# A change to a kernel

A Trainium2 kernel in Tile for eight cores. Each change is traced through the code before it is run; then its result is given, and at the end why.

## The inputs

From the reference program:

~~~python
kernel_name = 'mk_adj_preln_d4_adj_64_1405c8'
~~~

The reference program's inputs, by name, type and shape, before any split over the cores:

~~~text
x: bfloat16 [8, 2048, 64]
adj: bfloat16 [2048, 2048]
L0_gnn_embedding: bfloat16 [2048, 16]
L0_gnn_weight: bfloat16 [16, 3, 64, 64]
L0_gnn_bias: bfloat16 [16, 64]
L1_gnn_intervention_value: bfloat16 [1, 64]
L1_gnn_W1: bfloat16 [64, 128]
L1_gnn_b1: bfloat16 [64]
L1_gnn_W2: bfloat16 [64, 64]
L1_gnn_b2: bfloat16 [64]
L2_gnn_w_nl: bfloat16 [64, 2]
L2_gnn_b_nl: bfloat16 [64]
L2_gnn_w_out: bfloat16 [64, 64]
L2_gnn_b_out: bfloat16 [64]
L3_gnn_a: bfloat16 [128, 1]
~~~

## The kernel

This version passes the check below.

~~~python
from concourse import mybir
from concourse.masks import make_identity
BF = mybir.dt.bfloat16
F32 = mybir.dt.float32
A = mybir.AluOpType
AF = mybir.ActivationFunctionType
NT = 16
def input_shard_spec():
    return {"x": (("core_a", "core_b", "hbm"), None, None)}
def kernel(tc, ins, outs):
    nc = tc.nc
    out = outs[0]
    V, S, P, G = nc.vector, nc.scalar, nc.tensor, nc.gpsimd
    adj = ins["adj"]
    with (
        tc.sbuf_pool(name="cst", bufs=1) as cp,
        tc.sbuf_pool(name="work", bufs=1) as wp,
        tc.psum_pool(name="ps", bufs=1) as pp,
    ):
        S.preload_act_table_set("natural_log_exp_and_others")
        adj_cm = tc.sbuf_pool(name="adjp", bufs=1, side="right")
        ap_ = adj_cm.__enter__()
        xs = cp.tile([128, NT, 64], BF, name="xs")
        emb = cp.tile([128, NT, 16], BF, name="emb")
        nc.sync.dma_start(out=emb[:], in_=ins["L0_gnn_embedding"][:, :].rearrange("(t p) d -> p t d", p=128))
        nc.sync.dma_start(out=xs[:], in_=ins["x"][0].rearrange("(t p) c -> p t c", p=128))
        GROUPS = (2, 2, 4, 4, 2, 2)
        atg, where = [], []
        for g, sz in enumerate(GROUPS):
            atg.append(ap_.tile([128, NT, sz * 128], BF, name=f"at{g}"))
            where += [(g, i) for i in range(sz)]
        def at(n, m):
            g, i = where[n]
            return atg[g][:, m, 128 * i:128 * i + 128]
        def load_adj(g):
            n0 = sum(GROUPS[:g])
            nc.sync.dma_start_transpose(out=atg[g][:], in_=adj[n0 * 128:(n0 + GROUPS[g]) * 128, :])
        w0 = cp.tile([128, 3, 8, 64], BF, name="w0")
        wv = ins["L0_gnn_weight"][:, :, :, :].rearrange("(q t) k i o -> t k i q o", t=2)
        def load_w0(k):
            for d2 in range(2):
                nc.sync.dma_start(out=w0[64 * d2:64 * d2 + 64, k], in_=wv[d2, k])
        def ld(dst, src):
            G.dma_start(out=dst, in_=src)
        bias0 = cp.tile([16, 64], BF, name="bias0")
        load_adj(0)
        load_w0(0)
        load_adj(1)
        load_w0(1)
        for g in range(2, 6):
            load_adj(g)
        load_w0(2)
        ident = cp.tile([128, 128], BF, name="ident")
        make_identity(nc, ident[:])
        ld(bias0[:], ins["L0_gnn_bias"][:, :])
        def small_loads():
            w1 = cp.tile([64, 128], BF, name="w1")
            ld(w1[:], ins["L1_gnn_W1"][:, :])
            w2 = cp.tile([64, 64], BF, name="w2")
            ld(w2[:], ins["L1_gnn_W2"][:, :])
            b1r = cp.tile([1, 64], BF, name="b1r")
            ld(b1r[:], ins["L1_gnn_b1"][None, :])
            b2r = cp.tile([1, 64], BF, name="b2r")
            ld(b2r[:], ins["L1_gnn_b2"][None, :])
            b2c = cp.tile([64, 1], BF, name="b2c")
            ld(b2c[:], ins["L1_gnn_b2"][:, None])
            iv = cp.tile([1, 64], BF, name="iv")
            ld(iv[:], ins["L1_gnn_intervention_value"][:, :])
            return w1, w2, b1r, b2r, b2c, iv
        def small_loads2():
            wnl = cp.tile([128, 2], BF, name="wnl")
            bnl = cp.tile([64, 1], BF, name="bnl")
            wout = cp.tile([64, 64], BF, name="wout")
            boutr = cp.tile([1, 64], BF, name="boutr")
            ld(wnl[0:64], ins["L2_gnn_w_nl"][:, :])
            ld(wnl[64:128], ins["L2_gnn_w_nl"][:, :])
            ld(bnl[:], ins["L2_gnn_b_nl"][:, None])
            ld(wout[:], ins["L2_gnn_w_out"][:, :])
            ld(boutr[:], ins["L2_gnn_b_out"][None, :])
            a1d = cp.tile([128, 1], BF, name="a1d")
            a2d = cp.tile([128, 1], BF, name="a2d")
            av = ins["L3_gnn_a"]
            for h in range(2):
                ld(a1d[64 * h:64 * h + 64], av[0:64, :])
                ld(a2d[64 * h:64 * h + 64], av[64:128, :])
            arow = wp.tile([128, 128], BF, name="arow", tag="xc", bufs=3)
            ld(arow[:], av[:, :].rearrange("c o -> o c").partition_broadcast(128))
            return wnl, bnl, wout, boutr, a1d, a2d, arow
        safe = cp.tile([128, 1], F32, name="safe")
        unsafe = cp.tile([1, 1], mybir.dt.int32, name="unsafe")
        def check_bound():
            a2 = wp.tile([128, 128], F32, name="a2", tag="sq", bufs=2)
            G.tensor_tensor(a2[:], arow[:], arow[:], A.mult)
            n2 = wp.tile([128, 1], F32, name="n2", tag="ss", bufs=3)
            V.tensor_reduce(n2[:], a2[:], mybir.AxisListType.X, A.add)
            V.tensor_scalar(safe[:], n2[:], 12.5, None, A.is_le)
            V.tensor_scalar(unsafe[:], safe[0:1, :], -1.0, 1.0, A.mult, A.add)
        nhid = cp.tile([128, 128], BF, name="nhid")
        eps = cp.tile([128, 1], F32, name="eps")
        V.memset(eps[:], 1e-5)
        ones = cp.tile([1, 128], BF, name="ones")
        V.memset(ones[:], 1.0)
        onesc = cp.tile([128, 128], BF, name="onesc")
        V.memset(onesc[:], 1.0)
        def ln_stats(src3, n, key, E=None):
            E = E or V
            st = wp.tile([128, n, 6], F32, name=f"st{key}", tag="st", bufs=3)
            for t in range(n):
                V.bn_stats(st[:, t, :], src3[:, t, :])
            m2 = wp.tile([128, n], F32, name=f"m2{key}", tag="m2", bufs=3)
            dd = wp.tile([128, n], F32, name=f"dd{key}", tag="dd", bufs=3)
            vv = wp.tile([128, n], F32, name=f"vv{key}", tag="vv", bufs=3)
            E.tensor_tensor(dd[:], st[:, :, 1], st[:, :, 4], A.subtract)
            E.tensor_tensor(vv[:], st[:, :, 2], st[:, :, 5], A.add)
            if E is V:
                E.tensor_tensor(dd[:], dd[:], dd[:], A.mult)
                E.scalar_tensor_tensor(vv[:], dd[:], 16.0, vv[:], A.mult, A.add)
            else:
                E.tensor_scalar(dd[:], dd[:], 4.0, None, A.mult)
                E.tensor_tensor(dd[:], dd[:], dd[:], A.mult)
                E.tensor_tensor(vv[:], vv[:], dd[:], A.add)
            E.tensor_tensor(m2[:], st[:, :, 1], st[:, :, 4], A.add)
            E.tensor_scalar(m2[:], m2[:], -0.5, None, A.mult)
            return m2, vv, None
        def ln_apply(src3, n, dst3, key, stats, nact):
            m2, vv, _ = stats
            rs = wp.tile([128, n], F32, name=f"rs{key}", tag="rs", bufs=3)
            S.activation(rs[:], vv[:], AF.Ln, bias=eps[:], scale=1.0 / 64)
            S.activation(rs[:], rs[:], AF.Exp, scale=-0.5)
            if nact:
                nm = wp.tile([128, n], F32, name=f"nm{key}", tag="nm", bufs=3)
                G.tensor_tensor(nm[:, 0:nact], m2[:, 0:nact], rs[:, 0:nact], A.mult)
                for t in range(nact):
                    S.activation(dst3[:, t, :], src3[:, t, :], AF.Relu, bias=nm[:, t:t + 1], scale=rs[:, t:t + 1])
            nd = n - nact
            if nd:
                xm = wp.tile([128, nd, 64], F32, name=f"xm{key}", tag="xm", bufs=1)
                V.scalar_tensor_tensor(xm[:], m2[:, nact:n].unsqueeze(2).to_broadcast([128, nd, 64]), 1.0, src3[:, nact:n, :], A.mult, A.add)
                V.scalar_tensor_tensor(dst3[:, nact:n, :], xm[:], 0.0, rs[:, nact:n].unsqueeze(2).to_broadcast([128, nd, 64]), A.max, A.mult)
        def ln_center(x4, h4, key):
            sm = wp.tile([128, 4], F32, name=f"sm{key}", tag="sm", bufs=3)
            V.tensor_reduce(sm[:], x4, mybir.AxisListType.X, A.add)
            xc = wp.tile([128, 4, 64], F32, name=f"xc{key}", tag="xc", bufs=3)
            V.scalar_tensor_tensor(xc[:], sm[:].unsqueeze(2).to_broadcast([128, 4, 64]), -1.0 / 64, x4, A.mult, A.add)
            V.tensor_scalar(h4, xc[:], 0.0, None, A.max)
            return xc
        def ln_rstd(xc, key, on_act):
            ss = wp.tile([128, 4], F32, name=f"ss{key}", tag="ss", bufs=3)
            sq = wp.tile([128, 4, 64], F32, name=f"sq{key}", tag="sq", bufs=2)
            if on_act:
                for t in range(4):
                    S.activation(sq[:, t, :], xc[:, t, :], AF.Square, accum_out=ss[:, t:t + 1])
            else:
                S.activation(sq[:], xc[:], AF.Square)
                V.tensor_reduce(ss[:], sq[:], mybir.AxisListType.X, A.add)
            rs = wp.tile([128, 4], F32, name=f"rs{key}", tag="rs", bufs=3)
            S.activation(rs[:], ss[:], AF.Ln, bias=eps[:], scale=1.0 / 64)
            S.activation(rs[:], rs[:], AF.Exp, scale=-0.5)
            return rs
        def tpb(shape, nm):
            return pp.tile(shape, BF, name=nm, tag="tp", bufs=2)
        def upb(shape, nm):
            return pp.tile(shape, F32, name=nm, tag="up", bufs=2)
        dups = {}
        def dup(src, nm):
            d = dups[nm] = cp.tile([64, 2, 64], BF, name=f"dd_{nm}")
            V.tensor_copy(d[:, 0, :], src)
            V.tensor_copy(d[:, 1, :], src)
        def dup_t(src, nm):
            d = dups[nm]
            t = tpb([128, 64], f"dt_{nm}")
            P.transpose(t[:], d[:].rearrange("p a b -> p (a b)"), ident[0:64, 0:64])
            return t, d
        def fill_bd(b, src):
            S.activation(b[0:64, 0:64], src[0:64, :], AF.Copy)
            S.activation(b[64:128, 64:128], src[64:128, :], AF.Copy)
        BD = {nm: cp.tile([128, 128], BF, name=f"bd_{nm}") for nm in ("u2", "p2", "v", "l2", "s1a", "s1b")}
        bd_u2, bd_p2 = BD["u2"], BD["p2"]
        BD["1"] = bd_1 = cp.tile([128, 2, 2, 64], BF, name="bd_1")
        bd_v, bd_l2, s1w = BD["v"], BD["l2"], [BD["s1a"], BD["s1b"]]
        a2w = cp.tile([128, 2], BF, name="a2w")
        row8, const = {}, {}
        def prep_weights():
            t, _ = dup_t(w1[:, 0:64], "w1a")
            w1aT = cp.tile([64, 64], BF, name="w1aT")
            S.activation(w1aT[:], t[0:64, :], AF.Copy)
            for h in range(2):
                S.activation(bd_1[64 * h:64 * h + 64, h, 1, :], t[64 * h:64 * h + 64, :], AF.Copy)
            t, _ = dup_t(w1[:, 64:128], "w1b")
            w1bT = cp.tile([64, 64], BF, name="w1bT")
            S.activation(w1bT[:], t[0:64, :], AF.Copy)
            for h in range(2):
                S.activation(bd_1[64 * h:64 * h + 64, h, 0, :], t[64 * h:64 * h + 64, :], AF.Copy)
            yield
            t, w2d = dup_t(w2[:], "w2")
            fill_bd(bd_v, t)
            yield
            for bd, rhs, nm in ((bd_u2, w1bT, "u2"), (bd_p2, w1aT, "p2")):
                u = upb([128, 64], f"m_{nm}")
                P.matmul(u[:], w2d[:].rearrange("p a b -> p (a b)"), rhs[:], start=True, stop=True)
                fill_bd(bd, u)
            yield
            t, _ = dup_t(wout[:], "wo")
            woT = cp.tile([64, 64], BF, name="woT")
            S.activation(woT[:], t[0:64, :], AF.Copy)
            sf = cp.tile([128, 1], F32, name="sf")
            V.tensor_tensor(sf[:], wnl[:, 0:1], wnl[:, 1:2], A.add)
            V.tensor_scalar(sf[:], sf[:], float(2.0 ** -0.5), None, A.mult)
            S.activation(bd_l2[0:64, 0:64], t[0:64, :], AF.Copy, scale=sf[0:64])
            S.activation(bd_l2[64:128, 64:128], t[64:128, :], AF.Copy, scale=sf[64:128])
            for h in range(2):
                V.tensor_scalar(s1w[h][64 * h:64 * h + 64, :], a1d[64 * h:64 * h + 64, :].to_broadcast([64, 128]), safe[64 * h:64 * h + 64, :], None, A.mult)
                V.tensor_scalar(a2w[64 * h:64 * h + 64, h:h + 1], a2d[64 * h:64 * h + 64, :], safe[64 * h:64 * h + 64, :], None, A.mult)
            yield
            def rep(src):
                return src.unsqueeze(1).to_broadcast([src.shape[0], 8, 64])
            def bias_row(nm, col, mat, row):
                r = cp.tile([1, 8, 64], BF, name=f"row_{nm}")
                row8[nm] = r
                if col is None:
                    V.tensor_copy(r[:], rep(row[:]))
                else:
                    u = upb([1, 64], f"rp_{nm}")
                    P.matmul(u[:], col[:], mat[:], start=True, stop=row is None)
                    if row is not None:
                        P.matmul(u[:], ones[:, 0:1], row[:], start=False, stop=True)
                    V.tensor_copy(r[:], rep(u[:]))
            def replicate(nm, row, off):
                u = upb([128, 64], f"rep_{nm}")
                P.matmul(u[:], ones[:], row, start=True, stop=True)
                c = cp.tile([128, 64], F32, name=f"rep_{nm}")
                V.tensor_scalar(c[:], u[:], off, None, A.add)
                const[nm] = c
            bias_row("b1", None, None, b1r)
            bias_row("cu", b2c, w1bT, None)
            yield
            bias_row("c1", b2c, w1aT, b1r)
            replicate("cu", row8["cu"][:, 0, :], 0.0)
            replicate("b2m", b2r[:], -1.0)
            yield
            bias_row("l2", bnl, woT, boutr)
        x1 = wp.tile([128, NT, 64], F32, name="x1", tag="x1")
        x2 = wp.tile([128, NT, 64], F32, name="x2")
        acc = [pp.tile([128, 8, 64], F32, name=f"accA{h}", tag=f"accA{h}") for h in range(2)]
        y2a = [pp.tile([128, 8, 64], F32, name=f"accB{h}", tag=f"accB{h}") for h in range(2)]
        def mm(o, l, r, start=False, stop=False):
            P.matmul(o, l, r, start=start, stop=stop, skip_group_check=True)
        ET = mybir.EngineType
        order_cm = tc.manual_schedule(engines={ET.PE, ET.Activation, ET.DVE, ET.Pool})
        order_cm.__enter__()
        lp_cm = tc.sbuf_pool(name="l0", bufs=1)
        lp = lp_cm.__enter__()
        h0 = lp.tile([128, NT, 2, 64], BF, name="h0")
        embT = lp.tile([16, 2, 1024], BF, name="embT")
        embB = lp.tile([128, 8, 2048], BF, name="embB")
        y1d = lp.tile([128, NT, 2, 64], BF, name="y1d")
        y2d = lp.tile([128, NT, 2, 64], BF, name="y2d")
        erep = {}
        def repeat_emb(b, copy):
            erep[b] = lp.tile([128, 4, 16, 64], BF, name=f"erep{b}", tag="erep", bufs=2)
            copy(erep[b], emb[:, 4 * b:4 * b + 4, :].unsqueeze(3).to_broadcast([128, 4, 16, 64]))
        def copy_va(d, s_):
            V.tensor_copy(d[:, 0:2], s_[:, 0:2])
            S.activation(d[:, 2:4], s_[:, 2:4], AF.Copy)
        def copy_g(d, s_):
            G.tensor_copy(d[:], s_)
        def eb(b, groups, engines):
            for q2, e in zip(groups, engines):
                u = tpb([128, 2, 512], f"eb{b}_{q2}")
                for i in range(2):
                    q = 2 * q2 + i
                    for j in range(4):
                        P.transpose(u[:, i, 128 * j:128 * j + 128], erep[b][:, j, 2 * q:2 * q + 2, :].rearrange("p a b -> p (a b)"), ident[:])
                dst = embB[:, 2 * q2:2 * q2 + 2, 512 * b:512 * b + 512]
                if e == "A":
                    S.activation(dst, u[:], AF.Copy)
                else:
                    V.tensor_copy(dst, u[:])
        feats = (h0, y1d, y2d)
        pend = []
        def C(k, sb, tag="tp"):
            t = pp.tile([128, 256], BF, name=f"t{k}_{sb}", tag=tag, bufs=2)
            for j in range(2):
                P.transpose(t[:, 128 * j:128 * j + 128], feats[k][:, 2 * sb + j].rearrange("p a b -> p (a b)"), ident[:])
            u = lp.tile([128, 8, 256], BF, name=f"u{k}_{sb}", tag="u", bufs=4)
            V.tensor_tensor(u[:], embB[:, :, 256 * sb:256 * sb + 256], t[:].unsqueeze(1).to_broadcast([128, 8, 256]), A.mult)
            def cm():
                for j in range(2):
                    n = 2 * sb + j
                    for q in range(8):
                        mm(acc[n // 8][:, n % 8, :], u[:, q, 128 * j:128 * j + 128], w0[:, k, q, :], stop=k == 2 and q == 7)
            pend.append(cm)
        def F():
            pend.pop(0)()
        def y1(sb):
            y = upb([128, 2, 64], f"y1_{sb}")
            for j in range(2):
                for m in range(NT):
                    P.matmul(y[:, j, :], at(2 * sb + j, m), h0[:, m, 0, :], start=m == 0, stop=m == NT - 1)
            S.activation(y1d[:, 2 * sb:2 * sb + 2], y[:].unsqueeze(2).to_broadcast([128, 2, 2, 64]), AF.Copy)
        def y2(sb, ns=None):
            n0 = 2 * sb
            for n in ns or range(n0 + 2):
                for m in range(n0 + 2):
                    if n >= n0 or m >= n0:
                        mm(y2a[n // 8][:, n % 8, :], at(n, m), y1d[:, m, 0, :])
        def y2_out(b):
            S.activation(y2d[:, 4 * b:4 * b + 4], y2a[b // 2][:, 4 * (b % 2):4 * (b % 2) + 4, :].unsqueeze(2).to_broadcast([128, 4, 2, 64]), AF.Copy, scale=2.0)
        def emb_t(h):
            t = tpb([16, 1024], f"embTp{h}")
            for j in range(8):
                P.transpose(t[:, 128 * j:128 * j + 128], emb[:, 8 * h + j, :], ident[:])
            S.activation(embT[:, h, :], t[:], AF.Copy)
        def ln0(h, st):
            sl = slice(8 * h, 8 * h + 8)
            ln_apply(xs[:, sl, :], 8, h0[:, sl, 0, :], f"l0{h}", st, 0)
            V.tensor_copy(h0[:, sl, 1, :], h0[:, sl, 0, :])
        def init0(h):
            mm(acc[h][:].rearrange("p a b -> p (a b)"), ident[:], xs[:, 8 * h:8 * h + 8, :].rearrange("p a b -> p (a b)"), start=True)
            for j in range(8):
                mm(acc[h][:, j, :], embT[:, h, 128 * j:128 * j + 128], bias0[:])
        def init_y2(h):
            mm(y2a[h][:].rearrange("p a b -> p (a b)"), nhid[:], h0[:, 8 * h:8 * h + 8, 0, :], start=True)
        zero = lp.tile([128, 512], BF, name="zero")
        V.memset(zero[:], 0.0)
        warm = upb([128, 512], "warm")
        for _ in range(7):
            P.matmul(warm[:], zero[:, 0:128], zero[:], start=True, stop=True)
        repeat_emb(0, copy_va)
        repeat_emb(1, copy_g)
        emb_t(0)
        emb_t(1)
        V.tensor_scalar(nhid[:], ident[:], -0.5, None, A.mult)
        st0 = [ln_stats(xs[:, 0:8, :], 8, "l00")]
        init0(0)
        eb(0, (0,), "A")
        ln0(0, st0[0])
        st0.append(ln_stats(xs[:, 8:16, :], 8, "l01"))
        init0(1)
        eb(0, (1, 2), "AA")
        ln0(1, st0[1])
        eb(0, (3,), "A")
        w1, w2, b1r, b2r, b2c, iv = small_loads()
        repeat_emb(2, copy_g)
        eb(1, (0, 1, 2, 3), "AVAV")
        init_y2(0)
        init_y2(1)
        C(0, 0, "up")
        y1(0)
        repeat_emb(3, copy_g)
        wnl, bnl, wout, boutr, a1d, a2d, arow = small_loads2()
        for t in BD.values():
            G.memset(t[:], 0.0)
        G.memset(a2w[:], 0.0)
        C(0, 1, "up")
        eb(2, (0, 1), "AV")
        F()
        C(0, 2, "up")
        eb(2, (2, 3), "AV")
        F()
        y2(0)
        C(0, 3, "up")
        y1(1)
        F()
        eb(3, (0, 1), "AV")
        F()
        C(1, 0, "up")
        eb(3, (2, 3), "AV")
        y2(1)
        C(1, 1)
        y1(2)
        F()
        C(0, 4)
        y1(3)
        F()
        C(0, 5)
        for src, nm in ((w1[:, 0:64], "w1a"), (w1[:, 64:128], "w1b"), (w2[:], "w2")):
            dup(src, nm)
        y2(2)
        F()
        check_bound()
        C(1, 2)
        y2(3)
        F()
        C(1, 3)
        W = prep_weights()
        y1(4)
        next(W)
        F()
        C(0, 6)
        next(W)
        y1(5)
        F()
        dup(wout[:], "wo")
        next(W)
        C(0, 7)
        y2(4)
        next(W)
        F()
        C(1, 4)
        next(W)
        y2(5)
        next(W)
        next(W, None)
        F()
        C(1, 5)
        y1(6)
        F()
        F()
        C(1, 6)
        y2(6)
        y1(7)
        F()
        C(1, 7)
        y2(7, range(0, 8))
        y2_out(0)
        y2_out(1)
        y2(7, range(8, 16))
        C(2, 0)
        C(2, 1)
        y2_out(2)
        y2_out(3)
        F()
        v0 = wp.tile([128, NT, 64], BF, name="v0", tag="hh", bufs=2)
        def acc4(b):
            return acc[b // 2][:, 4 * (b % 2):4 * (b % 2) + 4, :]
        x1b = [x1[:, 4 * b:4 * b + 4, :] for b in range(4)]
        lnst = {}
        def LA(b):
            S.activation(x1b[b], acc4(b), AF.Copy)
            lnst[b] = ln_center(x1b[b], v0[:, 4 * b:4 * b + 4, :], f"l1{b}")
            if b == 0:
                V.tensor_copy(v0[0:1, 0, :], iv[:])
        def LB(b):
            lnst[b] = ln_rstd(lnst[b], f"l1{b}", True)
            if b == 0:
                S.activation(lnst[b][0:1, 0:1], ones[0:1, 0:1], AF.Copy)
        def new_banks(which, nm):
            return [pp.tile([128, 8, 64], F32, name=f"{nm}{h}", tag=f"acc{which}{h}") for h in range(2)]
        def new_u(nm):
            return wp.tile([128, NT, 64], BF, name=nm, tag="uu", bufs=2)
        def new_h(nm):
            return wp.tile([128, NT, 64], BF, name=nm, tag="hh", bufs=2)
        def init_banks(banks, row):
            for bank in banks:
                mm(bank[:].rearrange("p a b -> p (a b)"), ones[:], row8[row][:], start=True)
        def app(banks, u, ns, ms):
            for n in ns:
                for m in ms:
                    mm(banks[n // 8][:, n % 8, :], at(n, m), u[:, m, :], stop=m == NT - 1)
        hTq = {}
        def blk(x, b):
            return x[:, 4 * b:4 * b + 4, :]
        def trs(hh, b, nm, copy, nb=1):
            t = tpb([128, 2 * nb, 128], f"tr{nm}{b}")
            for p in range(2 * nb):
                i = 4 * b + 2 * p
                P.transpose(t[:, p, :], hh[:, i:i + 2, :].rearrange("p a b -> p (a b)"), ident[:])
            hTq[b] = wp.tile([128, 2 * nb, 128], BF, name=f"hT{nm}{b}", tag=f"hTq{nb}", bufs=4 if nb == 1 else 2)
            copy(hTq[b][:], t[:])
        def a_copy(d, x):
            S.activation(d, x, AF.Copy)
        def mix(b, bdu, u, evac, nm, nb=1, bdp=None, banks=None):
            us = upb([128, 4 * nb, 64], f"mx{nm}{b}")
            uf = us[:].rearrange("p a b -> p (a b)")
            for p in range(2 * nb):
                mm(uf[:, 128 * p:128 * p + 128], hTq[b][:, p, :], bdu[:], start=True, stop=True)
            evac(u[:, 4 * b:4 * (b + nb), :], us[:])
            if bdp is not None:
                bf = banks[b // 2][:].rearrange("p a b -> p (a b)")
                o = 256 * (b % 2)
                for p in range(2 * nb):
                    mm(bf[:, o + 128 * p:o + 128 * p + 128], hTq[b][:, p, :], bdp[:])
        banks = new_banks("B", "pre1")
        up1 = wp.tile([128, NT, 2, 64], BF, name="up1")
        u = up1[:, :, 0, :]
        init_banks(banks, "b1")
        def trs1(b):
            trs(v0, b, "s1", a_copy)
        def mix1(b):
            us = upb([128, 4, 128], f"mxs1{b}")
            for p in range(2):
                mm(us[:, 2 * p:2 * p + 2, :].rearrange("p a b -> p (a b)"), hTq[b][:, p, :], bd_1[:].rearrange("p a b c -> p (a b c)"), start=True, stop=True)
            for t in range(4):
                S.activation(up1[:, 4 * b + t].rearrange("p a b -> p (a b)"), us[:, t, :], AF.Copy, scale=lnst[b][:, t:t + 1])
        def pre1(b):
            mm(banks[b // 2][:, 4 * (b % 2):4 * (b % 2) + 4, :], ident[:], blk(up1, b)[:, :, 1, :])
        F()
        C(2, 2)
        F()
        LA(0)
        C(2, 3)
        F()
        C(2, 4)
        trs1(0)
        F()
        LB(0)
        LA(1)
        C(2, 5)
        F()
        mix1(0)
        C(2, 6)
        trs1(1)
        F()
        LB(1)
        LA(2)
        pre1(0)
        app(banks, u, range(0, 8), range(0, 4))
        C(2, 7)
        F()
        mix1(1)
        trs1(2)
        F()
        LB(2)
        LA(3)
        app(banks, u, range(8, 16), range(0, 4))
        pre1(1)
        mix1(2)
        app(banks, u, range(0, 8), range(4, 8))
        trs1(3)
        LB(3)
        app(banks, u, range(8, 16), range(4, 8))
        mix1(3)
        pre1(2)
        app(banks, u, range(0, NT), range(8, 12))
        pre1(3)
        lp_cm.__exit__(None, None, None)
        mp_cm = tc.sbuf_pool(name="maskp", bufs=1, reuse_waits="tile")
        mp = mp_cm.__enter__()
        mask = mp.tile([128, NT, 2048], BF, name="mask")
        def make_mask(E, tiles):
            for n in tiles:
                g, i = where[n]
                E.tensor_scalar(
                    mask[:, :, 1024 * (n // 8):1024 * (n // 8) + 1024].rearrange("j m (c p) -> j m c p", c=8)[:, :, :, 16 * (n % 8):16 * (n % 8) + 16],
                    atg[g][:, :, 128 * i:128 * i + 128].rearrange("j m (a c) -> j m c a", c=8), 0.5, None, A.is_gt)
        make_mask(V, range(0, 5))
        x1v = wp.tile([128, NT, 64], F32, name="x1v", tag="x1v")
        G.tensor_tensor(x1v[:], x1[:], const["b2m"][:].unsqueeze(1).to_broadcast([128, NT, 64]), A.add)
        make_mask(G, range(5, 9))
        def add_cu(d, x):
            V.tensor_tensor(d, x, const["cu"][:].unsqueeze(1).to_broadcast([128, x.shape[1], 64]), A.add)
        def relu_half(bank, hn, half):
            S.activation(hn[:, 8 * half:8 * half + 4, :], bank[:, 0:4, :], AF.Relu)
            V.tensor_scalar(hn[:, 8 * half + 4:8 * half + 8, :], bank[:, 4:8, :], 0.0, None, A.max)
        for step, masks in ((2, ((9, 10), (11,), (12, 13))), (3, ((14,), (15,), ()))):
            ms = range(12, 16) if step == 2 else range(8, 16)
            hn = new_h(f"hs{step}")
            nbanks, nu = new_banks("BA"[step % 2 == 0], f"pre{step}"), new_u(f"u{step}")
            nm = f"s{step}"
            app(banks, u, range(0, 8), ms)
            relu_half(banks[0], hn, 0)
            make_mask(V, masks[0][:1])
            app(banks, u, range(8, 11), ms)
            init_banks(nbanks, "c1")
            trs(hn, 0, nm, a_copy, 2)
            app(banks, u, range(11, 13), ms)
            mix(0, bd_u2, nu, add_cu, nm, 2, bd_p2, nbanks)
            app(banks, u, range(13, 16), ms)
            make_mask(V, masks[0][1:])
            relu_half(banks[1], hn, 1)
            make_mask(V, masks[1])
            app(nbanks, nu, range(0, 4), range(0, 8))
            trs(hn, 2, nm, a_copy, 2)
            app(nbanks, nu, range(4, 8), range(0, 8))
            mix(2, bd_u2, nu, add_cu, nm, 2, bd_p2, nbanks)
            make_mask(V, masks[2])
            app(nbanks, nu, range(8, 16), range(0, 8))
            banks, u = nbanks, nu
        h3s, h2 = new_h("hs4"), wp.tile([128, NT, 64], BF, name="h2")
        u2, obanks = new_u("ul2"), new_banks("A", "l2o")
        lnq = {}
        def bank4(bk, b):
            return bk[b // 2][:, 4 * (b % 2):4 * (b % 2) + 4, :]
        def q0(b):
            app(banks, u, range(4 * b, 4 * b + 4), range(8, 16))
            V.tensor_scalar(blk(h3s, b), bank4(banks, b), 0.0, None, A.max)
        def q1(b):
            trs(h3s, b, "sv", a_copy)
        def q2(b):
            def evac(d, x):
                V.tensor_tensor(d, x, blk(x1v, b), A.add)
            mix(b, bd_v, x2, evac, "sv")
            lnq[b] = ln_center(blk(x2, b), blk(h2, b), f"l2{b}")
        def q3(b):
            trs(h2, b, "s4", a_copy)
            lnq[b] = ln_rstd(lnq[b], f"l2{b}", False)
        def q4(b):
            def evac(d, x):
                V.tensor_tensor(d, x, lnq[b][:].unsqueeze(2).to_broadcast([128, 4, 64]), A.mult)
            mix(b, bd_l2, u2, evac, "s4")
        def q5(b):
            app(obanks, u2, range(NT), range(4 * b, 4 * b + 4))
        stages = (q0, q1, q2, q3, q4)
        for t in range(8):
            for k in range(4, -1, -1):
                if 0 <= t - k < 4:
                    stages[k](t - k)
            if t == 2:
                init_banks(obanks, "l2")
            if t in (5, 6, 7):
                q5(t - 5)
        h3 = new_h("h3")
        x3 = wp.tile([128, NT, 64], F32, name="x3", tag="x1v")
        rB = mp.tile([128, 2, 8, 128], BF, name="rB")
        s2p = pp.tile([128, NT], F32, name="s2p", tag="accB0")
        hsp = pp.tile([128, 64], F32, name="hsp", tag="accB1")
        tj, ntj, pj, qj = [wp.tile([128, NT], F32, name=nm) for nm in ("tj", "ntj", "pj", "qj")]
        hp = wp.tile([128, NT, 65], BF, name="hp")
        hq = wp.tile([128, NT, 65], BF, name="hq")
        def r0(b):
            app(obanks, u2, range(4 * b, 4 * b + 4), range(12, 16))
        def r1(b):
            x = blk(x3, b)
            V.tensor_tensor(x, bank4(obanks, b), blk(x2, b), A.add)
            st = wp.tile([128, 4, 6], F32, name=f"stl3{b}", tag="st", bufs=3)
            for t in range(4):
                V.bn_stats(st[:, t, :], x[:, t, :])
            m2, dd, vv, rs = [wp.tile([128, 4], F32, name=f"{nm}l3{b}", tag=nm, bufs=3) for nm in ("m2", "dd", "vv", "rs")]
            V.tensor_tensor(dd[:], st[:, :, 1], st[:, :, 4], A.subtract)
            V.tensor_tensor(vv[:], st[:, :, 2], st[:, :, 5], A.add)
            V.tensor_tensor(dd[:], dd[:], dd[:], A.mult)
            V.tensor_tensor(m2[:], st[:, :, 1], st[:, :, 4], A.add)
            V.scalar_tensor_tensor(vv[:], dd[:], 16.0, vv[:], A.mult, A.add)
            S.activation(rs[:], vv[:], AF.Ln, bias=eps[:], scale=1.0 / 64)
            S.activation(rs[:], rs[:], AF.Exp, scale=-0.5)
            xm = wp.tile([128, 4, 64], F32, name=f"xml3{b}", tag="xc", bufs=3)
            V.scalar_tensor_tensor(xm[:], m2[:].unsqueeze(2).to_broadcast([128, 4, 64]), -0.5, x, A.mult, A.add)
            lnq[b] = (xm, rs)
        def r2(b):
            xm, rs = lnq[b]
            V.scalar_tensor_tensor(blk(h3, b), xm[:], 0.0, rs[:].unsqueeze(2).to_broadcast([128, 4, 64]), A.max, A.mult)
        def r3(b):
            trs(h3, b, "s5", a_copy)
        def r4(b):
            c = slice(4 * b, 4 * b + 4)
            for p in range(2):
                P.matmul(s2p[:, 4 * b + 2 * p:4 * b + 2 * p + 2], hTq[b][:, p, :], a2w[:], start=True, stop=True, skip_group_check=True)
            S.activation(tj[:, c], s2p[:, c], AF.Exp, scale=-0.8)
            S.activation(pj[:, c], s2p[:, c], AF.Exp)
            S.activation(qj[:, c], s2p[:, c], AF.Exp, scale=0.2)
            G.tensor_scalar(ntj[:, c], tj[:, c], -1.0, None, A.mult)
        def r_rows(b):
            s1 = upb([128, 2, 2, 128], f"s1_{b}")
            for t in range(2):
                P.matmul(s1[:, t].rearrange("p a b -> p (a b)"), s1w[t][:], hTq[b][:].rearrange("p a b -> p (a b)"), start=True, stop=True)
            rh = rB[:, b // 2].rearrange("j c (n a) -> j n a c", a=16)
            for t in range(2):
                n0 = 4 * (b % 2) + t
                S.activation(rh[:, n0:n0 + 3:2], s1[:, t].rearrange("j n (a c) -> j n a c", c=8), AF.Exp, scale=0.8)
        def r5(b):
            c = slice(4 * b, 4 * b + 4)
            for hx, w in ((hp, pj), (hq, qj)):
                G.tensor_tensor(hx[:, c, 0:64], blk(h3, b), w[:, c].unsqueeze(2).to_broadcast([128, 4, 64]), A.mult)
                G.tensor_copy(hx[:, c, 64:65], w[:, c].unsqueeze(2))
        def hsum(b):
            for m in range(4 * b, 4 * b + 4):
                mm(hsp[:], onesc[:], h3[:, m, :], start=m == 0, stop=m == NT - 1)
        for b in range(4):
            r0(b)
        flag = nc.values_load(unsafe[:], engines=(ET.PE, ET.Activation, ET.DVE), min_val=0, max_val=1)
        for t in range(6):
            if t >= 2:
                r3(t - 2)
                r4(t - 2)
                if t < 4:
                    r_rows(t - 2)
                r5(t - 2)
            if t < 4:
                r1(t)
            if 1 <= t < 5:
                r2(t - 1)
        for b in range(4):
            hsum(b)
        TINY = float(2.0 ** -100)
        er = wp.tile([1, 4, 65], BF, name="er")
        V.tensor_scalar(er[:, :, 0:64], hsp[0:1, :].unsqueeze(1).to_broadcast([1, 4, 64]), TINY, None, A.mult)
        V.memset(er[:, :, 64:65], 2048.0 * TINY)
        adj_cm.__exit__(None, None, None)
        at_cm = tc.sbuf_pool(name="attp", bufs=1, side="right", reuse_waits="tile")
        atp = at_cm.__enter__()
        o4 = atp.tile([128, NT, 64], BF, name="o4")
        recv = [atp.tile([128, 8, 8 if h == 0 else 4, 64], BF, name=f"recv{h}") for h in range(3)]
        x3d = tc.dram_tile((2048, 64), F32, name="x3_rows")
        x3p = wp.tile([128, NT, 64], F32, name="x3p", tag="x1")
        nc.sync.dma_start(out=x3d[:, :].rearrange("(t p) c -> p t c", p=128), in_=x3[:])
        nc.sync.dma_start(out=x3p[:].rearrange("p (h c) k -> p h c k", h=2), in_=x3d[:, :].rearrange("(h p c) k -> p h c k", h=2, c=8))
        def slow_attention():
            BIG = 1e30
            identf, onesf = [atp.tile([128, 128], F32, name=nm) for nm in ("identf", "onesf")]
            V.tensor_copy(identf[:], ident[:])
            V.memset(onesf[:], 1.0)
            for h in range(2):
                V.tensor_copy(s1w[h][64 * h:64 * h + 64, :], a1d[64 * h:64 * h + 64, :].to_broadcast([64, 128]))
                V.tensor_copy(a2w[64 * h:64 * h + 64, h:h + 1], a2d[64 * h:64 * h + 64, :])
            for b in range(4):
                for p in range(2):
                    P.matmul(s2p[:, 4 * b + 2 * p:4 * b + 2 * p + 2], hTq[b][:, p, :], a2w[:], start=True, stop=True, skip_group_check=True)
            s2f = atp.tile([128, NT], F32, name="s2f")
            V.tensor_copy(s2f[:], s2p[:])
            s1f, M = [mp.tile([128, 512], F32, name=f"slow{k}") for k in range(2)]
            mx = mp.tile([128, 2, 512], F32, name="slow_mx")
            oT = mp.tile([65, 512], F32, name="slow_oT")
            mxc = mp.tile([128, 4], F32, name="slow_mxc")
            z, ez = [mp.tile([128, 4, 64], F32, name=f"slow_z{k}") for k in range(2)]
            rd = mp.tile([128, 4, 1], F32, name="slow_rd")
            e = atp.tile([128, 8, 512], F32, name="slow_e")
            p = atp.tile([128, 8, 512], BF, name="slow_p")
            def neighbours(h, q):
                V.tensor_scalar(e[:], mask[:, 8 * h:8 * h + 8, 512 * q:512 * q + 512], BIG, -BIG, A.mult, A.add)
                V.tensor_tensor(e[:], e[:], s2f[:, 8 * h:8 * h + 8].unsqueeze(2).to_broadcast([128, 8, 512]), A.add)
            for q in range(4):
                c0 = 4 * (q % 2)
                for b in range(2):
                    s1 = upb([128, 2, 2, 128], f"slow_s1{q}{b}")
                    for t in range(2):
                        P.matmul(s1[:, t].rearrange("p a b -> p (a b)"), s1w[t][:], hTq[2 * (q // 2) + b][:].rearrange("p a b -> p (a b)"), start=True, stop=True)
                    for t in range(2):
                        V.tensor_copy(s1f[:].rearrange("j (c n a) -> j n a c", c=4, n=8)[:, 4 * b + t:4 * b + t + 3:2],
                                      s1[:, t].rearrange("j n (a c) -> j n a c", c=8)[:, :, :, c0:c0 + 4])
                for h in range(2):
                    neighbours(h, q)
                    V.tensor_reduce(mx[:, h, :], e[:].rearrange("p m i -> p i m"), mybir.AxisListType.X, A.max)
                V.tensor_tensor(mx[:, 0, :], mx[:, 0, :], mx[:, 1, :], A.max)
                mxp = upb([128, 4, 128], f"slow_mx{q}")
                for c in range(4):
                    P.transpose(mxp[:, c, :], mx[:, 0, 128 * c:128 * c + 128], identf[:])
                V.tensor_reduce(mxc[:], mxp[:], mybir.AxisListType.X, A.max)
                V.tensor_tensor(M[:].rearrange("p (c i) -> p c i", c=4), identf[:].unsqueeze(1).to_broadcast([128, 4, 128]),
                                mxc[:].unsqueeze(2).to_broadcast([128, 4, 128]), A.mult)
                mxb = upb([128, 512], f"slow_mb{q}")
                P.matmul(mxb[:], onesf[:], M[:], start=True, stop=True)
                V.tensor_tensor(M[:], s1f[:], mxb[:], A.add)
                V.scalar_tensor_tensor(M[:], M[:], 0.2, M[:], A.mult, A.max)
                o = upb([65, 512], f"slow_o{q}")
                for h in range(2):
                    neighbours(h, q)
                    V.tensor_tensor(e[:], e[:], s1f[:].unsqueeze(1).to_broadcast([128, 8, 512]), A.add)
                    V.scalar_tensor_tensor(e[:], e[:], 0.2, e[:], A.mult, A.max)
                    V.tensor_tensor(e[:], e[:], M[:].unsqueeze(1).to_broadcast([128, 8, 512]), A.subtract)
                    S.activation(p[:], e[:], AF.Exp)
                    for m in range(8):
                        P.matmul(o[:], hp[:, 8 * h + m, :], p[:, m, :], start=h == 0 and m == 0, stop=h == 1 and m == 7)
                V.tensor_copy(oT[:], o[:])
                r = upb([128, 4, 65], f"slow_r{q}")
                for c in range(4):
                    P.transpose(r[:, c, :], oT[:, 128 * c:128 * c + 128], identf[0:65, 0:65])
                V.reciprocal(rd[:], r[:, :, 64:65])
                V.tensor_tensor(z[:], r[:, :, 0:64], rd[:].to_broadcast([128, 4, 64]), A.mult)
                S.activation(ez[:], z[:], AF.Exp)
                V.tensor_scalar(z[:], z[:], 0.0, -1.0, A.max, A.add)
                V.scalar_tensor_tensor(z[:], ez[:], 1.0, z[:], A.min, A.add)
                V.tensor_tensor(blk(x3p, q), blk(x3p, q), z[:], A.add)
            V.memset(er[:, :, 0:64], 0.0)
            for t in (hp, hq):
                V.memset(t[:], 0.0)
        with tc.If(flag == 0, preferred_fallthrough_block=False) as safe_arm:
            pass
        with safe_arm.Else():
            slow_attention()
        qtag = ["accA0", "accA1", "accB0", "accB1"]
        nb = [pp.tile([128, 4, 65], F32, name=f"nb{q}", tag=qtag[q]) for q in range(4)]
        KIND = ("SV SV SV VV SV SV SV VV VV VG SV VV SV VG SV SV VG VG SV VG SV VG SV SV SV VG SV SV SV SV VG SV ").split()
        ORDER = ("p0 p1 r2 m0 p2 m1 u0 p3 u1 r3 m2 p4 m3 u2 p9 u3 p5 m4 m9 p7 u4 p6 m5 p13 u5 p10 m6 m13 u9 m7 u6 p12 "
            "p8 u7 p16 p14 m8 m16 u13 m10 u8 p15 p11 u10 p17 p18 m11 m17 u16 m12 u11 p20 m14 u12 p19 u14 p22 p21 "
            "m19 u17 m15 p23 m18 u15 p25 u18 p24 oa m21 u19 p26 m20 m22 u20 p30 u22 m25 u21 p27 ob p28 m23 m30 "
            "u25 p29 m24 u23 m26 u24 p31 m27 u26 m28 u27 u30 m29 u28 m31 u29 u31 ").split()
        pts = {}
        def rows(x, c):
            return x[:, 128 * c:128 * c + 128]
        def mk(k):
            return mask[:, k % 16, 1024 * (k // 16):1024 * (k // 16) + 1024]
        def make(k):
            pts[k] = pt = atp.tile([128, 1024], BF, name=f"pt{k}", tag="pt", bufs=10)
            rr = rB[:, k // 16].rearrange("p a b -> p (a b)")
            m = k % 16
            if KIND[k][0] == "V":
                V.tensor_scalar(pt[:], rr, tj[:, m:m + 1], None, A.max)
            else:
                S.activation(pt[:], rr, AF.Relu, bias=ntj[:, m:m + 1])
        def masked(k):
            (V if KIND[k][1] == "V" else G).tensor_tensor(pts[k][:], pts[k][:], mk(k), A.mult)
        def use(k):
            for c in range(8):
                o = nb[2 * (k // 16) + c // 4][:, c % 4, :]
                if KIND[k][0] == "S":
                    mm(o, rows(mk(k), c), hq[:, k % 16, :])
                mm(o, rows(pts[k][:], c), hp[:, k % 16, :])
        def att_init(half):
            for q in (2 * half, 2 * half + 1):
                mm(nb[q][:].rearrange("p a b -> p (a b)"), ones[:], er[:].rearrange("p a b -> p (a b)"), start=True)
        zs = {}
        def out_a(q):
            rd = wp.tile([128, 4, 1], F32, name=f"rd{q}", tag="rd", bufs=2)
            V.reciprocal(rd[:], nb[q][:, :, 64:65])
            z = wp.tile([128, 4, 64], F32, name=f"z{q}", tag="z", bufs=2)
            V.tensor_tensor(z[:], nb[q][:, :, 0:64], rd[:].to_broadcast([128, 4, 64]), A.mult)
            e = wp.tile([128, 4, 64], F32, name=f"e{q}", tag="e", bufs=2)
            S.activation(e[:], z[:], AF.Exp)
            zs[q] = (z, e)
        def out_b(q):
            z, e = zs[q]
            V.scalar_tensor_tensor(z[:], z[:], 0.0, blk(x3p, q), A.max, A.add)
        def out_c(q):
            z, e = zs[q]
            V.scalar_tensor_tensor(o4[:, 4 * q:4 * q + 4, :], e[:], 1.0, z[:], A.min, A.add)
        def stores(h, n, i0, c0):
            for g in range(2):
                (nc.scalar if h and g else nc.sync).dma_start(
                    out=out[4 * g:4 * g + 4, i0:i0 + 1024, :].rearrange("r (p c) k -> p r c k", c=8)[:, :, c0:c0 + n, :],
                    in_=recv[h][:, 4 * g:4 * g + 4])
        def broadcast(cc, h, o0, n):
            return cc.remote_dma_broadcast_einops(
                recv[h][:].rearrange("p r t c -> p r (t c)"),
                o4[:, o0:o0 + n, :].rearrange("p t c -> p (t c)"),
                remote_sem=cc.sems[min(h, len(cc.sems) - 1) if h != 1 else 0], repeat="R p f -> S p R f")
        def send_first():
            with tc.collective(replica_groups=[list(range(8))], shared_outs=[recv[0][:]], sems=1) as cc:
                inc = broadcast(cc, 0, 0, 8)
                cc.wait_inc(cc.sems[0], inc, acquire=[recv[0][:]])
            stores(0, 8, 0, 0)
        def finish_second():
            out_a(2)
            out_a(3)
            out_b(2)
            out_c(2)
            with tc.collective(replica_groups=[list(range(8))], shared_outs=[recv[1][:], recv[2][:]], sems=2) as cc:
                inc1 = broadcast(cc, 1, 8, 4)
                out_b(3)
                out_c(3)
                inc2 = broadcast(cc, 2, 12, 4)
                cc.wait_inc(cc.sems[0], inc1, acquire=[recv[1][:]])
                stores(1, 4, 1024, 0)
                cc.wait_inc(cc.sems[1], inc2, acquire=[recv[2][:]])
            stores(2, 4, 1024, 4)
        att_init(0)
        att_init(1)
        for tok in ORDER:
            if tok[0] == "r":
                r_rows(int(tok[1]))
            elif tok == "oa":
                out_a(0)
                out_a(1)
            elif tok == "ob":
                for f in (out_b, out_c):
                    f(0)
                    f(1)
                send_first()
            else:
                {"p": make, "m": masked, "u": use}[tok[0]](int(tok[1:]))
        finish_second()
        order_cm.__exit__(None, None, None)
        at_cm.__exit__(None, None, None)
        mp_cm.__exit__(None, None, None)
~~~

## The check

Each version is built for the chip and then run in the instruction-level simulator with its race detector on. The run must end, and the outputs must be finite and agree with the reference within bounds. A version can fail by a data race, a semaphore race, a deadlock, NaN or inf, wrong values, a read of memory that it has not written, or a refusal by the build. The simulator fills memory that was never written with NaN and refuses most reads of bytes that still belong to an earlier tile. Tile gives a tile its slot at its first write; tiles of one tag take their slots in the order in which the code first writes them, while other ready work may be reordered; a deadlock over slots is found when the kernel is built.

## Change 1, to the kernel above

~~~diff
--- before.py
+++ after.py
@@ -659,23 +659,18 @@
         for b in range(4):
             r0(b)
         flag = nc.values_load(unsafe[:], engines=(ET.PE, ET.Activation, ET.DVE), min_val=0, max_val=1)
-        for t in range(6):
-            if t >= 2:
+        for t in range(5):
+            if 2 <= t < 4:
                 r3(t - 2)
                 r4(t - 2)
-                if t < 4:
-                    r_rows(t - 2)
+                r_rows(t - 2)
                 r5(t - 2)
             if t < 4:
                 r1(t)
-            if 1 <= t < 5:
+            if t >= 1:
                 r2(t - 1)
-        for b in range(4):
-            hsum(b)
         TINY = float(2.0 ** -100)
         er = wp.tile([1, 4, 65], BF, name="er")
-        V.tensor_scalar(er[:, :, 0:64], hsp[0:1, :].unsqueeze(1).to_broadcast([1, 4, 64]), TINY, None, A.mult)
-        V.memset(er[:, :, 64:65], 2048.0 * TINY)
         adj_cm.__exit__(None, None, None)
         at_cm = tc.sbuf_pool(name="attp", bufs=1, side="right", reuse_waits="tile")
         atp = at_cm.__enter__()
@@ -752,19 +747,27 @@
                 V.scalar_tensor_tensor(z[:], ez[:], 1.0, z[:], A.min, A.add)
                 V.tensor_tensor(blk(x3p, q), blk(x3p, q), z[:], A.add)
             V.memset(er[:, :, 0:64], 0.0)
-            for t in (hp, hq):
+            for t in [hp, hq] + s1w:
                 V.memset(t[:], 0.0)
-        with tc.If(flag == 0, preferred_fallthrough_block=False) as safe_arm:
-            pass
-        with safe_arm.Else():
-            slow_attention()
-        qtag = ["accA0", "accA1", "accB0", "accB1"]
-        nb = [pp.tile([128, 4, 65], F32, name=f"nb{q}", tag=qtag[q]) for q in range(4)]
-        KIND = ("SV SV SV VV SV SV SV VV VV VG SV VV SV VG SV SV VG VG SV VG SV VG SV SV SV VG SV SV SV SV VG SV ").split()
-        ORDER = ("p0 p1 r2 m0 p2 m1 u0 p3 u1 r3 m2 p4 m3 u2 p9 u3 p5 m4 m9 p7 u4 p6 m5 p13 u5 p10 m6 m13 u9 m7 u6 p12 "
-            "p8 u7 p16 p14 m8 m16 u13 m10 u8 p15 p11 u10 p17 p18 m11 m17 u16 m12 u11 p20 m14 u12 p19 u14 p22 p21 "
-            "m19 u17 m15 p23 m18 u15 p25 u18 p24 oa m21 u19 p26 m20 m22 u20 p30 u22 m25 u21 p27 ob p28 m23 m30 "
-            "u25 p29 m24 u23 m26 u24 p31 m27 u26 m28 u27 u30 m29 u28 m31 u29 u31 ").split()
+        nb = []
+        def guard():
+            for b in range(4):
+                hsum(b)
+            V.tensor_scalar(er[:, :, 0:64], hsp[0:1, :].unsqueeze(1).to_broadcast([1, 4, 64]), TINY, None, A.mult)
+            V.memset(er[:, :, 64:65], 2048.0 * TINY)
+            with tc.If(flag == 0, preferred_fallthrough_block=False) as safe_arm:
+                pass
+            with safe_arm.Else():
+                slow_attention()
+            for q, tag in enumerate(("accA0", "accA1", "accB0", "accB1")):
+                nb.append(pp.tile([128, 4, 65], F32, name=f"nb{q}", tag=tag))
+            att_init(0)
+            att_init(1)
+        KIND = ("SV SV VG VV SV VG VG VV VG SV SV SV VV SV SV VV VG VG SV SV VV VG SV SV SV SV VG SV VG SV SV SV ").split()
+        ORDER = ("p0 p2 p3 a2 b2 m0 a3 p1 m3 b3 h u0 u3 m1 p4 p5 u1 p7 r2 m2 m4 r3 p6 u4 m7 p9 p12 u7 p8 p10 m5 u2 m9 "
+            "m12 u9 p11 m10 u12 p13 m6 u5 m11 u10 p15 u11 p14 p16 m13 p18 m8 u6 u13 m14 m15 u14 p19 p17 u15 m18 "
+            "p22 m16 u8 m19 u18 p20 u19 p23 oa p24 m17 u16 m20 p21 u20 p26 m22 p25 m21 u17 ob u22 p27 p28 p29 m23 "
+            "m26 u21 m24 u23 p30 m25 u24 m27 u25 p31 m28 u26 m29 u27 m30 u29 m31 u30 u31 u28 ").split()
         pts = {}
         def rows(x, c):
             return x[:, 128 * c:128 * c + 128]
@@ -833,10 +836,15 @@
                 stores(1, 4, 1024, 0)
                 cc.wait_inc(cc.sems[1], inc2, acquire=[recv[2][:]])
             stores(2, 4, 1024, 4)
-        att_init(0)
-        att_init(1)
         for tok in ORDER:
-            if tok[0] == "r":
+            if tok == "h":
+                guard()
+            elif tok in ("a2", "a3"):
+                r3(int(tok[1]))
+            elif tok in ("b2", "b3"):
+                r4(int(tok[1]))
+                r5(int(tok[1]))
+            elif tok in ("r2", "r3"):
                 r_rows(int(tok[1]))
             elif tok == "oa":
                 out_a(0)
~~~

### Trace

1. Hunks in order.
 - Loop after `r0`: `range(5)`; `r3/r4/r_rows/r5` run only for b = 0, 1, while `r1` and `r2` still run for b = 0..3. The `hsum` loop and both `er` writes leave this place.
 - `slow_attention`: the final memset also covers both `s1w` tiles.
 - If/Else, `nb` tiles (accA0, accA1, accB0, accB1), hsum, `er` writes and `att_init` move into `guard()`. New KIND and ORDER strings are given.
 - Token loop: `h`, `a2/a3` (`r3`), `b2/b3` (`r4`, `r5`), and `r2/r3` (`r_rows`).

2. Loop by hand. t=0: `r1(0)`. t=1: `r1(1)`, `r2(0)`. t=2: `r3,r4,r_rows,r5` of 0, `r1(2)`, `r2(1)`. t=3: the same for 1, then `r1(3)`, `r2(2)`. t=4: `r2(3)`. All four h3 blocks are written. Tag `xc` has 3 slots: `r1(3)` takes the first block's slot, whose reader `r2(0)` was issued at t=1. `x3` is complete for the `x3d` store, since every `r1` ran.

3. Are `tj`, `ntj`, `pj`, `qj`, `hp`, `hq` written before use? p0, p2, p3, p1 need columns 0..3 (b=0), and p4, p5, p7, p6 need b=1; both come from the loop. p9, p12 and later follow b2 and b3. Uses of `hp` and `hq` by the u tokens start at u0, after b3 and h, so all 16 columns exist. `rB[:, 0]` needs `r_rows(0)` and `r_rows(1)`, both in the loop; `rB[:, 1]` is first read by p16, long after tokens r2 and r3. No unwritten read arises here.

4. Does `slow_attention` inside h have its inputs? It reads `hTq[0..3]`: 0 and 1 from the loop, 2 and 3 from a2 and a3, both before h. Tag `hTq1` has 4 slots and nothing with that tag is allocated after a3, so all four remain live for the later `r_rows(2)` and `r_rows(3)`. `s2p` is rewritten there only after the exps of `r4(3)`. It reads `hp` as the value operand, complete after b3, then zeroes it. `er[:, :, 0:64]` is zeroed after guard's write and before `att_init`. The values survive in the right order.

5. `[hp, hq] + s1w`: `s1w` is `[BD["s1a"], BD["s1b"]]`, so list addition is legal, and VectorE memset on a [128,128] BF tile in SBUF is ordinary. After it, `r_rows(2)` and `r_rows(3)` give exp(0) = 1, finite, multiplied by a zero `hp`. On the safe arm nothing changes: `s1w` keeps its weights.

6. PSUM. `s2p` is in accB0; `r4` for b=0 and 1 precedes p0, b=2 and 3 come at b2, b3. Each matmul is `start=True` on its own two columns. The start clears bits, not data, as the Trainium skill's PSUM page states, and nothing accumulates there, so earlier columns stay. `hsp` in accB1 is one group: start at m=0, stop at m=15, with no other start in that bank between, because hsum is contiguous in guard.
 `nb0/nb1` take accA0/accA1 after `obanks`, whose last readers are `r1(0..3)`. `nb2` follows the `s2p` reads, and `nb3` follows the VectorE read of `hsp` into `er`. 4×65×4 = 1040 bytes fits a bank. Each nb bank gets one start in `att_init` and u tokens begin later, so accumulation is intact.

7. ORDER completeness. p: 0,2,3,1,4,5,7,6,9,12,8,10,11,13,15,14, then 16,18,19,17,22,20,23,24,21,26,25,27..31: 32 in all. m: 0,3,1,2,4,7,5,9,12,10,6,11,13,8,14,15, then 18,16,19,17,20,22,21,23,26,24,25,27..31: 32. u: 0,3,1,4,7,2,9,12,5,10,11,6,13,14,15,8, then 18,19,16,20,17,22,21,23..27,29,30,31,28: 32. Each m follows its p and each u its m. KIND has 32 entries. `oa` follows u8, the last of u0..u15, so `out_a(0)` and `out_a(1)` read finished banks.

8. Can the ten `pt` slots deadlock? Live count peaks at 8, at p29. With strict rotation the 11th, p8, takes p0's slot (u0 earlier). The 12th, p10 (KIND SV, ScalarE), takes p2's, and u2 comes after p10. Does u2 need anything behind p10? It needs m2 on GpSimd, p2 on VectorE, and PE work up to u7, all issued earlier; m7 needs p7 on VectorE. So p10 merely waits.
 Likewise, with strict rotation, p18 (ScalarE) would take p6's slot with u6 later: u6 needs m6 on GpSimd, issued earlier, and on PE u6 stands right behind u11. p22 would take p8's slot with u8 later: u8 needs m8 on GpSimd, already issued, and PE's u15 needs m15, whose p15 is on VectorE. p14 would take p5's after u5, and p25 would take p16's after u16. The last, p31, takes p20's after u20. No cycle.

9. Engine orders before h. ScalarE: p0, copy of a2, exps of b2, copy of a3, p1, exps of b3. PE: a2 transposes, b2 matmuls, a3, b3, hsum. p0 waits for `ntj` of b=0, from GpSimd in the loop. The b2 matmul waits for the a2 copy, which sits behind p0 only. VectorE: p2, p3, m0, m3, then `er`. m0 waits for p0. No circular wait.

10. Space. `pt` is now first written before the slow tiles instead of after them, in pool `attp`. The set of tiles is unchanged, each under its own tag with bufs=1 apart from the ten `pt`, so the pool's total is unaltered. `pt` bytes over old `atg` tiles are ordered by `reuse_waits="tile"`; the last adjacency readers (`r0` and the masks) are issued earlier.

11. Conditional. The flag is loaded on PE, ScalarE and VectorE, the engines that `slow_attention` uses; the added memsets are VectorE. GpSimd's `hp` and `hq` writes for b=2, 3 precede h, and Tile tracks those tiles. Three `up` users remain as before: rows 0 and 1 before the If, rows 2 and 3 after it. How the builder joins waits across the arms does not show in the lines; the arms touch the same kinds of tile plus `s1w`.

12. Names: `att_init`, `TINY`, `hsum` and `nb` are closures bound before the token loop calls `guard()`. `nb` is filled in index order by append, as `use` and `out_a` index it.

13. Weighing: no fault was found. The riskiest new access is the move of blocks 2 and 3 of `r3/r4/r5` into the token stream, next to the slow arm's reading of `hTq` and `hp`; the placement `a2 b2 m0 a3 p1 m3 b3 h` closes it. The early p0..p3 need only `rB[:, 0]` and b=0 columns. The forecast is a pass, with some remainder for slot handling around the conditional.

Verdict before the run: it passes the check (chance of passing: 83 in 100).

### Result

The version passed the check.

## Why change 1 passed

A near version deadlocked:

~~~text
concourse.bass_interp.DeadlockException: Deadlock detected!
Tile nb2_3494 (needed by I-3498, InstMatmult from kernel.py::247) is waiting for a slot of tag 'accB0' of pool 'ps' (bufs=1); all of that tag's slots are held by s2p_2917.
If the tiles on a line above must be live at the same time, raise bufs= for their tag or give some of them another tag.
Core 0, ins I-3499, InstMatmult from kernel.py::247 deadlocked waiting for instruction I-3498, InstMatmult from kernel.py::247 to start in instruction I-3499
Core 0, ins I-3500, InstMatmult from kernel.py::247 deadlocked waiting for instruction I-3499, InstMatmult from kernel.py::247 to start in instruction I-3500
[cut]
~~~

From that version to this one:

~~~diff
--- before.py
+++ after.py
@@ -748,5 +748,5 @@
                 V.tensor_tensor(blk(x3p, q), blk(x3p, q), z[:], A.add)
             V.memset(er[:, :, 0:64], 0.0)
-            for t in (hp, hq):
+            for t in [hp, hq] + s1w:
                 V.memset(t[:], 0.0)
         nb = []
@@ -765,5 +765,5 @@
             att_init(1)
         KIND = ("SV SV VG VV SV VG VG VV VG SV SV SV VV SV SV VV VG VG SV SV VV VG SV SV SV SV VG SV VG SV SV SV ").split()
-        ORDER = ("p0 p2 p3 a2 b2 m0 a3 p1 m3 h u0 u3 b3 m1 p4 p5 u1 p7 r2 m2 m4 r3 p6 u4 m7 p9 p12 u7 p8 p10 m5 u2 m9 "
+        ORDER = ("p0 p2 p3 a2 b2 m0 a3 p1 m3 b3 h u0 u3 m1 p4 p5 u1 p7 r2 m2 m4 r3 p6 u4 m7 p9 p12 u7 p8 p10 m5 u2 m9 "
             "m12 u9 p11 m10 u12 p13 m6 u5 m11 u10 p15 u11 p14 p16 m13 p18 m8 u6 u13 m14 m15 u14 p19 p17 u15 m18 "
             "p22 m16 u8 m19 u18 p20 u19 p23 oa p24 m17 u16 m20 p21 u20 p26 m22 p25 m21 u17 ob u22 p27 p28 p29 m23 "
~~~

The change moves `r4(2)` and `r4(3)` out of the loop into the token stream, while `guard()` hands their bank on. `s2p` holds tag `accB0` of pool `ps` (bufs=1), and `nb2` takes the same tag; its first write is the `mm` in `att_init(1)`, called inside `guard()`.

So every access to `s2p` has to be issued before that write. The new ORDER begins `p0 p2 p3 a2 b2 m0 a3 p1 m3 b3 h`: `b3` runs `r4(3)`, whose three exps are the last `s2p` reads outside the slow arm, and the slow arm's reads lie in `guard()` before the `nb` tiles. The slot is then free when `att_init(1)` starts.

The near version had `m3 h u0 u3 b3`. There `r4(3)` still writes and reads `s2p` after `att_init(1)` in PE's fixed order, so `nb2` waits for a slot that `s2p` cannot give up. The message says this: `Tile nb2_3494` needs `accB0`, held by `s2p_2917`, and later matmuls queue behind it.

The `s1w` memset is the other difference. It concerns only what `r_rows` of 2 and 3 compute after the slow arm, and has no part in this slot wait.

On a chip. No chip run of this version is shown, and a pass in the simulator leaves that open.

The trace in hindsight. The forecast was right. Steps 6 and 9 decide it: `r4` for b=2 and 3 stands at `b2` and `b3`, before `h`, so `nb2` follows the `s2p` reads.

Step 8 holds: counting makes less uses, 30 makes stand against 22 uses at p29, so 8 are live there, and no other point has more.

Step 11 slips twice, without effect on the verdict. It says "Three `up` users" but lists four, one `s1` tile for each of rows 0 to 3. It also counts `s1w` as new to the arms, although `slow_attention` already wrote and read `s1w` before the change and the other arm is empty.

On the doubt of step 11, the pass shows that the conditional builds in its new place and that the arm the run took ends correctly; which arm that was is not shown.

To carry over. When work on a PSUM tile is moved later in a manually ordered stream, check that its last access still comes before the first write of the next tile that shares its tag with bufs=1.
